# A change to a kernel

A Trainium2 kernel in Tile. Each change is traced through the code before it is run; then its result is given, and at the end why.

## The inputs

From the reference program:

~~~python
kernel_name = 'mk_conv_seq_d4_conv_nchw256_6ddeb5'
~~~

The reference program's inputs, by name, type and shape:

~~~text
x: float32 [16, 256, 28, 28]
L0_conv_weights: float32 [256, 256, 3, 3]
L0_conv_gamma: float32 [256]
L0_conv_beta: float32 [256]
L1_conv_a_move: float32 [256]
L1_conv_a_alpha1: float32 [256]
L1_conv_a_alpha2: float32 [256]
L1_conv_a_w: float32 [256, 256, 3, 3]
L1_conv_a_bn1: float32 [4, 256]
L1_conv_a_bn2: float32 [4, 256]
L1_conv_a_scale: float32 [256]
L1_conv_a_se_w1: float32 [32, 256]
L1_conv_a_se_b1: float32 [32]
L1_conv_a_se_w2: float32 [256, 32]
L1_conv_a_se_b2: float32 [256]
L1_conv_f_move: float32 [256]
L1_conv_f_alpha2: float32 [256]
L1_conv_f_w: float32 [256, 256]
L1_conv_f_bn1: float32 [4, 256]
L1_conv_f_bn2: float32 [4, 256]
L1_conv_f_scale: float32 [256]
L1_conv_f_se_w1: float32 [32, 256]
L1_conv_f_se_b1: float32 [32]
L1_conv_f_se_w2: float32 [256, 32]
L1_conv_f_se_b2: float32 [256]
L2_conv_w1: float32 [256, 256, 3, 3]
L2_conv_w2: float32 [256, 256, 3, 3]
L2_conv_g1: float32 [256]
L2_conv_b1: float32 [256]
L2_conv_g2: float32 [256]
L2_conv_b2: float32 [256]
L2_conv_g3: float32 [256]
L2_conv_b3: float32 [256]
L2_conv_a1: float32 [256]
L2_conv_a2: float32 [256]
L2_conv_a3: float32 [256]
L3_conv_Wq: float32 [64, 256]
L3_conv_Wk: float32 [64, 256]
L3_conv_Wv: float32 [64, 256]
L3_conv_Wp: float32 [256, 64]
~~~

## The kernel

This version passes the check below. Parts that the changes do not touch are left out, as marked.

~~~python
from contextlib import ExitStack
import concourse.bass as bass
import concourse.tile as tile
from concourse import mybir
from concourse.masks import make_identity
from concourse._compat import with_exitstack
F32 = mybir.dt.float32
FR = mybir.dt.float32r
BF16 = mybir.dt.bfloat16
I16 = mybir.dt.int16
I32 = mybir.dt.int32
AF = mybir.ActivationFunctionType
ALU = mybir.AluOpType
AX = mybir.AxisListType
ET = mybir.EngineType
PSUM = bass.MemoryType.PSUM
P = 128
B = 16
S = 28
N = S * S
HN = N // 2
HR = S // 2
K9 = 256 * 9
# ... lines 24 to 29 stand in the diff
VECS = (
    ["g0", "b0", "a_move", "a_alpha1", "a_alpha2"]
    + [f"a_bn1_{i}" for i in range(4)] + [f"a_bn2_{i}" for i in range(4)]
    + ["a_scale", "a_se_b2", "f_move", "f_alpha2"]
    + [f"f_bn1_{i}" for i in range(4)] + [f"f_bn2_{i}" for i in range(4)]
    + ["f_scale", "f_se_b2", "g1", "b1", "g2", "b2", "g3", "b3", "a1", "a2", "a3"]
)
@with_exitstack
def conv_seq_kernel(ctx: ExitStack, tc: tile.TileContext, d: dict, out: bass.AP):
    nc = tc.nc
    V, A, T = nc.vector, nc.scalar, nc.tensor
    const = ctx.enter_context(tc.tile_pool(name="const", bufs=1))
    wpool = ctx.enter_context(tc.tile_pool(name="wpool", bufs=1))
    small = ctx.enter_context(tc.tile_pool(name="small", bufs=3))
    xpool = ctx.enter_context(tc.tile_pool(name="xpool", bufs=1))
    dram = ctx.enter_context(tc.tile_pool(name="dram", bufs=1, space=bass.MemoryType.DRAM))
    vec = const.tile([P, len(VECS), 2], F32, name="vec")
    nc.sync.dma_start(out=vec, in_=d["vecs"])
    def pv(name):
# ... lines 49 to 70 stand in the diff
        V.tensor_tensor(o, a, b, op)
        return o
    def inv_std(name, var):
        v, r, t = vtile(name + "_v"), vtile(name + "_r"), vtile(name + "_t")
        V.tensor_scalar(v, var, EPS, None, ALU.add)
        A.activation(t, v, AF.Sqrt)
        V.reciprocal(r, t)
        tt(t, r, r, ALU.mult)
        tt(t, t, v, ALU.mult)
        V.tensor_scalar(t, t, -0.5, 1.5, ALU.mult, ALU.add)
        return tt(r, r, t, ALU.mult)
    def affine(name, inv, gamma, beta, mean):
        s, c = vtile(name + "_s"), vtile(name + "_c")
        tt(s, gamma, inv, ALU.mult)
        tt(c, mean, s, ALU.mult)
        tt(c, beta, c, ALU.subtract)
        return s, c
    def load_taps(pool, src, k, g, tag="st", bufs=2):
        st = pool.tile([P, 3, 256], F32, tag=tag, name="st", bufs=bufs)
        nc.sync.dma_start(out=st, in_=src[k, :, 3 * g:3 * g + 3, :])
        return st
    def packed_weights(pool, **kw):
# ... lines 93 to 100 stand in the diff
            n = chunks.index((k, g))
# ... lines 102 to 118 stand in the diff
                T.matmul(part[:, mo:mo + 1], lhsT=ab[:, mo * P:(mo + 1) * P], rhs=ones, start=True, stop=True)
            if k == 0 and g == 0:
                V.tensor_scalar(total, part, 1.0 / K9, None, ALU.mult)
            else:
                V.scalar_tensor_tensor(total, part, 1.0 / K9, total, ALU.mult, ALU.add)
        return [[lambda c=c, f=f: f(*c) for c in chunks] for f in (sign, add_up)]
    def both(first, second):
        def run(f, s):
            f()
            s()
        return [lambda f=f, s=s: run(f, s) for f, s in zip(first, second)]
    def split2(dsts, st):
# ... lines 131 to 167 stand in the diff
        m, v = vtile(name + "_m"), vtile(name + "_var")
        for k in range(2):
            mv = small.tile([P, 2], F32, tag="mv", name="mv")
            V.bn_aggr(mv, st[:, k].rearrange("p c s -> p (c s)"))
            V.tensor_copy(m[:, k:k + 1], mv[:, 0:1])
            V.tensor_copy(v[:, k:k + 1], mv[:, 1:2])
        return m, v
    def sign_bn(name, sf, m, v, gamma, beta):
        t = vtile(name + "_sv")
        tt(t, sf, sf, ALU.mult)
        tt(t, t, v, ALU.mult)
        r = inv_std(name, t)
        tt(r, r, sf, ALU.mult)
        return affine(name, r, gamma, beta, m)
    def combine(name, a, f, c=0.0):
# ... lines 183 to 189 stand in the diff
    x2d = [dram.tile([P, 2, N], F32, name=f"x2d_{b}") for b in range(B)]
    x2 = [None] * B
    def room_x2(b, pool=xpool, bufs=3):
        x2[b] = pool.tile([P, 2, N], F32, tag="x2", name=f"x2_{b}", bufs=bufs)
    def load_x2(b, *room):
        room_x2(b, *room)
        nc.sync.dma_start(out=x2[b], in_=x2d[b])
    with tc.tile_pool(name="ps_conv", bufs=3, space=PSUM) as psc, \
            tc.tile_pool(name="ps_sm", bufs=2, space=PSUM) as pss:
# ... lines 199 to 212 stand in the diff
                xs[b] = ph.tile([P, 2, N], F32, tag="xs", name=f"xs{b}", bufs=4)
                nc.sync.dma_start(out=xs[b], in_=d["x"][b])
# ... lines 215 to 234 stand in the diff
                st = ph.tile([P, 3, 256], F32, tag="st", name="st", bufs=2)
                nc.sync.dma_start(out=st, in_=d["w1"][k, :, c::3, :])
                V.tensor_scalar(st, st, -1.0, 1.0, ALU.max, ALU.min)
                a, s, m = (quarter(t)[:, 0:256] for t in ("t1", "up", "vp"))
                tt(a, st[:, 0, :], st[:, 2, :], ALU.add)
                tt(s, a, st[:, 1, :], ALU.add)
                tt(m, a, st[:, 1, :], ALU.subtract)
                for u, (w, f) in enumerate(((st[:, 0, :], 1.0), (s, 0.5), (m, 0.5), (st[:, 2, :], 1.0))):
                    hi, lo = (x[:, k, c, u, :] for x in w1)
                    A.activation(hi, w, AF.Copy, scale=f)
                    V.scalar_tensor_tensor(lo, w, f, hi.bitcast(F32), ALU.mult, ALU.subtract)
            def fw_step():
                st = ph.tile([P, 3, 256], F32, tag="st", name="stf", bufs=2)
# ... lines 248 to 275 stand in the diff
            zb1 = tt(vtile("zb1"), bi0, pv("a_move"), ALU.add)
            ra1, ra2, rf2 = (combine("r" + q, pv(q), -1.0, 1.0) for q in ("a_alpha1", "a_alpha2", "f_alpha2"))
            ns1, ns3, nc3, nbi0 = (combine(q, v, -1.0) for q, v in (("ns1", s1), ("ns3", s3), ("nc3", c3), ("nbi0", bi0)))
            zb2 = tt(vtile("zb2"), c2, pv("f_move"), ALU.add)
            mix_x, mix_y, mix_c, s24 = (const.tile([P, 2, 2], F32, name=n) for n in ("mix_x", "mix_y", "mix_c", "s24"))
            w_1, w_2, b_1 = (ph.tile(sh, F32, name=n) for sh, n in (([P, 2, P], "se1"), ([P, 256], "se2"), ([64, 1], "seb")))
            hidden = [ph.tile([P, 2], F32, name=f"hidden{i}") for i in range(3)]
            for t in (w_1, w_2, *hidden):
                nc.gpsimd.memset(t, 0.0)
            for g, (q, scale, shift, s_) in enumerate((("a", pv("a_scale"), bi0, s2), ("f", pv("f_scale"), c2, s4))):
                V.tensor_scalar(mix_x[:, g], scale, 1.0 / N, None, ALU.mult)
                V.tensor_scalar(mix_y[:, g], scale, -1.0 / N, 1.0 / N, ALU.mult, ALU.add)
                tt(mix_c[:, g], scale, shift, ALU.mult)
                V.tensor_copy(s24[:, g], s_)
                rows = slice(32 * g, 32 * g + 32)
                nc.sync.dma_start(out=w_1[:, :, rows], in_=d[f"se1_{q}"])
                nc.sync.dma_start(out=w_2[rows], in_=d[f"se2_{q}"])
                nc.sync.dma_start(out=b_1[rows], in_=d[f"seb_{q}"])
            def hidden_sums(p):
                ps = pss.tile([P, 2], F32, tag="sm", name="hid")
                for k in range(2):
                    T.matmul(ps, lhsT=w_1[:, k, :], rhs=p[:, :, k], start=(k == 0), stop=(k == 1))
                return [ps[32 * g:32 * g + 32, g:g + 1] for g in range(2)]
# ... lines 299 to 305 stand in the diff
                    sums[t] = [small.tile([P, 2, 2], F32, tag=q, name=f"{q}{t}", bufs=4) for q in ("sx", "sy")]
                    for g in range(2):
                        if not 0 <= t - 1 - g < B:
                            for v in sums[t]:
                                nc.gpsimd.memset(v[:, g], 0.0)
                return sums[t]
            def full(tag, name, bufs):
                return ph.tile([P, N], F32, tag=tag, name=name, bufs=bufs)
            def relu_neg(ap, bias=0.0, scale=-1.0):
                r = full("rn", "rn", 4)
                A.activation(r if len(ap.shape) == 2 else halves(r), ap, AF.Relu, bias=bias, scale=scale)
                return r
            def enter(b):
                sx = sums_of(b + 1)[0][:, 0]
                for k in range(2):
                    x = xs[b][:, k, :]
                    V.scalar_tensor_tensor(
                        x, ns[b][:, k, :], sc0[:, k:k + 1], x, ALU.mult, ALU.add, accum_out=sx[:, k:k + 1]
                    )
                    A.activation(inner(pads[b % 2], k), img(x), AF.Sign, bias=zb1[:, k:k + 1], saturate=False)
            def transform(b):
                rows = pads[b % 2].rearrange("p k (i two) c -> p k two i c", two=2)
                e, o = rows[:, :, 0], rows[:, :, 1]
                e0, e1, o0, o1 = e[:, :, 0:HR], e[:, :, 1:HR + 1], o[:, :, 0:HR], o[:, :, 1:HR + 1]
                terms = (
                    (e0, e1, ALU.subtract), (o0, e1, ALU.add), (e1, o0, ALU.subtract), (o0, o1, ALU.subtract)
                )
                for pair in ((1, 2), (0, 3)):
# ... lines 334 to 340 stand in the diff
                    r = relu_neg(x, nbi0[:, k:k + 1])
                    V.scalar_tensor_tensor(x, r, ra1[:, k:k + 1], x, ALU.mult, ALU.add)
            def conv(b, mo, u, ps):
                n = 0
                for k in range(2):
                    for w in w1:
                        for c in range(3):
# ... lines 348 to 354 stand in the diff
                            n += 1
            ys, us = {}, {}
            pairs = {}
            def conv_pair(b, mo, i, u):
                if i == 0:
                    pairs[b, mo, u > 0 and u < 3] = conv_ps()
                conv(b, mo, u, pairs[b, mo, u > 0 and u < 3][:, i, :HN])
            def sum_pair(b, mo):
                ps = pairs.pop((b, mo, True))
                t1, up, vp = quarter("t1"), quarter("up"), quarter("vp")
                A.activation(t1, ps[:, 0, :HN], AF.Identity, bias=c1[:, mo:mo + 1], scale=s1[:, mo:mo + 1])
                V.scalar_tensor_tensor(up, ps[:, 1, :HN], s1[:, mo:mo + 1], t1, ALU.mult, ALU.add)
                V.scalar_tensor_tensor(vp, ps[:, 1, :HN], ns1[:, mo:mo + 1], t1, ALU.mult, ALU.add)
                pairs[b, mo] = (up, vp)
            def rows_out(b, mo):
                ps = pairs.pop((b, mo, False))
                up, vp = pairs.pop((b, mo))
                y = full("yu", f"y{b}_{mo}", 6)
                ys[b, mo] = y
                two = y.rearrange("p (a two b) -> p two a b", two=2, b=S)
                for i, (t, s) in enumerate(((up, s1), (vp, ns1))):
                    V.scalar_tensor_tensor(
                        two[:, i], ps[:, i, :HN].rearrange("p (a b) -> p a b", b=S), s[:, mo:mo + 1],
                        t.rearrange("p (a b) -> p a b", b=S), ALU.mult, ALU.add,
                    )
                pairs[b, mo] = relu_neg(y)
            def prelu_out(b, mo):
                y = ys[b, mo]
                V.scalar_tensor_tensor(
                    y, pairs.pop((b, mo)), ra2[:, mo:mo + 1], y, ALU.mult, ALU.add,
                    accum_out=sums_of(b + 1)[1][:, 0, mo:mo + 1],
                )
            def gates_hidden(t):
                x, y = sums_of(t)
                p, r = (small.tile([P, 2, 2], F32, tag=f"g{i}", name=f"g{i}") for i in range(2))
                tt(p, x, mix_x, ALU.mult)
                tt(r, y, mix_y, ALU.mult)
                tt(p, p, r, ALU.add)
                h = hidden[t % 3]
                for g, ps in enumerate(hidden_sums(p)):
                    rows = slice(32 * g, 32 * g + 32)
                    A.activation(h[rows, g:g + 1], ps, AF.Relu, bias=b_1[rows])
                return h
            def gates(h):
                ps = pss.tile([P, 2, 2], F32, tag="sm", name="gate")
# ... lines 400 to 402 left out
                for i, b2 in enumerate((pv("a_se_b2"), pv("f_se_b2"))):
                    for k in range(2):
                        A.activation(g[:, i, k:k + 1], ps[:, k, i:i + 1], AF.Sigmoid, bias=b2[:, k:k + 1])
                return tt(g, g, s24, ALU.mult)
            z2 = [None] * B
            def branch1_a(b, g):
                for k in range(2):
                    y = ys[b, k]
                    A.activation(y, y, AF.Identity, bias=ones, scale=g[:, k:k + 1])
            def branch1_b(b):
                sv = sums_of(b + 2)[0][:, 1]
                room_x2(b)
                z2[b] = ph.tile([P, 2, N], FR, tag="z2", name=f"z2_{b}", bufs=1)
                for k in range(2):
                    v = x2[b][:, k, :]
                    V.scalar_tensor_tensor(
                        v, xs[b][:, k, :], bi0[:, k:k + 1], ys.pop((b, k)), ALU.add, ALU.mult,
                        accum_out=sv[:, k:k + 1],
                    )
                    A.activation(z2[b][:, k, :], v, AF.Sign, bias=zb2[:, k:k + 1])
            def conv1x1(b):
                for mo in range(2):
                    ps = conv_ps()
# ... lines 426 to 438 left out
            def unit_a(b):
                for mo in range(2):
                    m, ps = slice(mo, mo + 1), us[b, mo][:, :, :HN]
                    u = full("yu", f"u{b}_{mo}", 6)
                    if b == B - 1 and mo == 1:
                        V.tensor_scalar(halves(u), ps, s3[:, m], c3[:, m], ALU.mult, ALU.add)
                    else:
                        A.activation(halves(u), ps, AF.Identity, bias=c3[:, m], scale=s3[:, m])
                    us[b, mo] = (u, relu_neg(ps, nc3[:, m], ns3[:, m]))
            def unit_b(b):
                su = sums_of(b + 2)[1][:, 1]
                for mo in range(2):
                    u, r = us[b, mo]
                    V.scalar_tensor_tensor(
                        u, r, rf2[:, mo:mo + 1], u, ALU.mult, ALU.add, accum_out=su[:, mo:mo + 1]
                    )
            def branch2(b, g):
                for k in range(2):
                    v = x2[b][:, k, :]
                    V.scalar_tensor_tensor(v, us.pop((b, k))[0], g[:, k:k + 1], v, ALU.mult, ALU.add)
                    for i in range(2):
                        V.bn_stats(stats[:, k, 2 * b + i, :], v[:, i * HN:(i + 1) * HN])
                nc.gpsimd.dma_start(out=x2d[b], in_=x2[b])
            w2a = [packed_weights(wpool, tag="wa"), None]
            steps = both(*sign_weights(ph, w2a, d["w2a"], sf1, pss, spare_dve=True))[:5]
            enter(0)
            transform(0)
            for b in range(B + 2):
                now, one, two, ahead = b < B, 0 <= b - 1 < B, 0 <= b - 2 < B, b + 1 < B
                if now:
                    for i, u in enumerate((1, 2)):
# ... lines 470 to 495 left out
                if b + 2 < B:
                    load_x(b + 2, True)
# ... lines 498 to 504 left out
                if now:
                    sum_pair(b, 1)
                    for i, u in enumerate((0, 3)):
# ... lines 508 to 514 left out
                    prelu_out(b, 1)
                if b >= 2 and steps:
                    steps.pop(0)()
        ppool = ctx.enter_context(tc.tile_pool(name="ppool", bufs=1))
        pt = [ppool.tile([P, 2, N], F32, name=f"p_{b}") for b in range(B)]
# ... lines 520 to 576 stand in the diff
            tt(bg3, bg3, cc, ALU.add)
            A.activation(small.tile([P, 2], F32, tag="mv", name="e"), sg3, AF.Exp, scale=0.0)
    wqk = const.tile([P, 2, P], F32, name="wqk")
    wv = const.tile([P, 2, 64], F32, name="wv")
    wp = const.tile([P, 256], F32, name="wp")
# ... lines 582 to 585 left out
    va = [const.tile([MC, NC_, P], F32, tag=f"pad{i}", name=f"va{i}") for i in range(2)]
    for i in range(2):
        nc.gpsimd.memset(va[i][:, :, 64:P], 1.0)
    worst = const.tile([P, 4 * B], F32, name="worst")
    nc.gpsimd.memset(worst, 0.0)
    xd = [dram.tile([P, 2, N], F32, name=f"xd_{b}") for b in range(B)]
    finish = (sg3, bg3, pt, x2d, x2, load_x2, xd)
    attend_unshifted(tc, d, out, wqk, wv, wp, va, worst, pv, finish)
    w1_, ok, flag = (small.tile([P, 1], t, name=n) for t, n in ((F32, "w1_"), (F32, "ok"), (I32, "flag")))
    V.tensor_reduce(w1_, worst, AX.X, ALU.add)
    V.tensor_scalar(ok, w1_, LIMIT, None, ALU.is_le)
    with tc.tile_pool(name="ps_ok", bufs=1, space=PSUM) as pool:
        count = pool.tile([P, 1], F32, name="count")
        T.matmul(count[0:1, :], lhsT=ok, rhs=ones, start=True, stop=True)
        V.tensor_scalar(flag[0:1, :], count[0:1, :], -1.0, float(P), ALU.mult, ALU.add)
    again = nc.values_load(flag[0:1, 0:1], min_val=0, max_val=P)
    with tc.If(again > 0):
# ... lines 603 to 605 left out
def halves(ap):
    return ap.rearrange("p (h n) -> p h n", h=2)
def project_v(nc, pool, v_, x, wv):
    ps = two_banks(pool, "mi")
# ... lines 610 to 615 left out
    nc.scalar.copy(v_[:, :, 0:64], ps[:MC, 0, :NC_ * 64].rearrange("p (c r) -> p c r", r=64))
@with_exitstack
def attend_unshifted(ctx, tc, d, out, wqk, wv, wp, va, worst, pv, finish):
    nc = tc.nc
    V, A, T = nc.vector, nc.scalar, nc.tensor
    sg3, bg3, x, x2d, x2, load_x2, xd = finish
    ph = ctx.enter_context(tc.tile_pool(name="ph3", bufs=1))
    pssc = ctx.enter_context(tc.tile_pool(name="ps_sc", bufs=2, space=PSUM))
# ... lines 624 to 626 left out
    ones = ph.tile([MC, 64], F32, name="ones64")
    nc.gpsimd.memset(ones, 1.0)
    na3 = ph.tile([P, 2], F32, name="na3")
    V.tensor_scalar(na3, pv("a3"), -1.0, 1.0, ALU.mult, ALU.add)
    def buf(name, bufs, dt=F32, shape=(P, 2, HN)):
        return ph.tile(list(shape), dt, tag=name, name=name, bufs=bufs)
    def one_bank(pool, tag):
        return pool.tile([P, 512], F32, tag=tag, name=tag)
    def finish_a(b, n=slice(0, N)):
        for k in range(2):
            v = x[b][:, k, n]
            A.activation(v, v, AF.Identity, bias=bg3[:, k:k + 1], scale=sg3[:, k:k + 1])
            if b < 3:
                V.tensor_tensor(v, v, x2[b][:, k, n], ALU.add)
        if b >= 3:
            nc.gpsimd.dma_start(out=x[b], in_=x2d[b], accum_op=ALU.add)
    def finish_b(b, n=slice(0, N)):
        for k in range(2):
            if n.start == 0:
                rls[k] = buf(f"rl{k}", 1, shape=(P, N))
            A.activation(rls[k][:, n], x[b][:, k, n], AF.Relu, scale=-1.0)
    def finish_c(b, n=slice(0, N)):
        for k in range(2):
            v = x[b][:, k, n]
            V.scalar_tensor_tensor(v, rls[k][:, n], na3[:, k:k + 1], v, ALU.mult, ALU.add)
        if n.stop == N:
# ... lines 653 to 655 left out
    def queries_keys(b):
        ps = two_banks(psmi, "mi")
        q, k_ = qs[b], ks[b] = buf("q", 2, shape=(P, HN)), buf("k", 2)
# ... lines 659 to 664 left out
        A.copy(k_[64:P], ps[64:P, :, :HN])
        for h in range(2):
            A.copy(q[64 * h:64 * h + 64], ps[0:64, h, :HN])
        V.tensor_copy(k_[0:64], ps[64:P, :, :HN])
    es, sums = {}, {}
    def scores(b, c):
        ps, k_ = two_banks(pssc, "sc"), ks[b].rearrange("p h n -> p (h n)")
        for h in range(2):
            rows = slice(64 * h, 64 * h + 64)
            T.matmul(
                ps[:MC, h, :HN], lhsT=k_[rows, c * MC:(c + 1) * MC], rhs=qs[b][rows], start=True, stop=True
            )
        e = es[b, c] = buf("es", 7, shape=(MC, 2, HN))
        A.activation(e, ps[:MC, :, :HN], AF.Exp, scale=0.125)
    def sum_up(b, *cs):
        for c in cs:
            late, e = c > 3, es[b, c]
            if c in (1, 5):
                sums[b, late] = buf(f"sum{c}", 2, shape=(MC, 2, HN))
# ... lines 684 to 696 left out
    os, dns = [None] * B, [None] * B
    def take_values(b, n=slice(0, HN)):
        if n.start == 0:
            os[b] = (buf("o", 2, shape=(P, HN)), buf("r", 2, shape=(P, HN)))
        A.copy(os[b][0][:, n], avs[b][:, n])
    def denominators(b):
        dns[b] = one_bank(pssm, "sm")
        parts = [sums[b, False], sums[b, True], es[b, NC_ - 1]] if b == B - 1 else [sums[b, True]]
        for i, e in enumerate(parts):
            side_by_side(dns[b], ones, e, i == 0, i == len(parts) - 1)
# ... lines 707 to 716 stand in the diff
            for k in range(2):
                T.matmul(
                    ps[:MC, c * 64:(c + 1) * 64], lhsT=x[b][:, k, c * MC:(c + 1) * MC], rhs=wv[:, k, :],
                    start=(k == 0), stop=(k == 1),
                )
        A.copy(va[b % 2][:, :, 0:64], ps[:MC, :NC_ * 64].rearrange("p (c r) -> p c r", r=64))
    def project(b, mo, ps=None, n=slice(0, HN)):
        ps = ps or two_banks(psmi, "mi")
        for h in range(2):
            rows = slice(64 * h, 64 * h + 64)
            T.matmul(
                ps[:, h, n], lhsT=wp[rows, mo * P:(mo + 1) * P], rhs=os[b][0][rows, n], start=True, stop=True
            )
        v = halves(x[b][:, mo, :])[:, :, n]
        V.tensor_tensor(v, ps[:, :, n], v, ALU.add)
    def store(b, mo=slice(0, 2)):
        nc.sync.dma_start(out=out[b][:, mo], in_=x[b][:, mo])
    for b in range(3):
        load_x2(b)
    for h in range(2):
        for step in (finish_a, finish_b, finish_c):
            step(0, slice(h * HN, h * HN + HN))
# ... lines 739 to 744 left out
    with tc.manual_schedule(engines={ET.PE, ET.Activation, ET.DVE, ET.Pool}):
        for b in range(B):
            last = b == B - 1
            if b > 1:
                project(b - 2, 0)
            scores(b, 1)
            sum_up(b, 1)
            scores(b, 2)
            if b > 0:
# ... lines 754 to 766 stand in the diff
                if b > 0:
                    sum_all(b - 1)
            if b + 2 < B:
                finish_c(b + 2)
            scores(b, 4)
            scores(b, 5)
            if b > 1:
                project(b - 2, 1)
                store(b - 2)
# ... lines 776 to 781 stand in the diff
                denominators(b - 1)
                invert(b - 1)
            scores(b, 6)
            if last:
                project(b - 1, 0)
# ... lines 787 to 790 left out
            if last:
                project(b - 1, 1)
                store(b - 1)
            else:
                take_values(b)
                if b > 0:
                    normalize(b - 1)
        b = B - 1
        denominators(b)
        pss = [two_banks(pssc, "sc") for mo in range(2)]
        parts = [slice(0, HN // 2), slice(HN // 2, HN)]
        for n in parts:
            take_values(b, n)
# ... lines 804 to 809 stand in the diff
            store(b, slice(mo, mo + 1))
@with_exitstack
def attend_shifted(ctx, tc, d, out, wqk, wv, wp, va, xd):
    nc = tc.nc
    V, A, T = nc.vector, nc.scalar, nc.tensor
    ph = ctx.enter_context(tc.tile_pool(name="ph4", bufs=1))
    pssc = ctx.enter_context(tc.tile_pool(name="ps_sc", bufs=2, space=PSUM))
    psav = ctx.enter_context(tc.tile_pool(name="ps_av", bufs=1, space=PSUM))
    psmi = ctx.enter_context(tc.tile_pool(name="ps_mi", bufs=1, space=PSUM))
    ident = ph.tile([P, P], F32, name="ident")
    make_identity(nc, ident)
    qk = [ph.tile([65, 2, N], F32, name=f"qk{i}") for i in range(2)]
# ... lines 822 to 824 left out
    x2 = [None] * B
    def load(b):
        x2[b] = ph.tile([P, 2, N], F32, tag="x", name=f"x_{b}", bufs=5)
        nc.sync.dma_start(out=x2[b], in_=xd[b])
    def qkv(b):
        q, k_, v_ = qa[b % 2], ka[b % 2], va[b % 2]
        ps = two_banks(psmi, "mi")
        for k in range(2):
            for h in range(2):
                T.matmul(
                    ps[:, h, :HN], lhsT=wqk[:, k, :], rhs=x2[b][:, k, h * HN:(h + 1) * HN],
                    start=(k == 0), stop=(k == 1),
                )
        A.copy(halves(q[0:64, :]), ps[0:64, :, :HN])
        V.tensor_copy(halves(k_[0:64, :]), ps[64:P, :, :HN])
        project_v(nc, psmi, v_, x2[b], wv)
    def row_max(b):
        q, k_ = qa[b % 2], ka[b % 2]
        nm = ph.tile([MC, NC_], F32, tag="nm", name="nm", bufs=2)
# ... lines 844 to 852 left out
    def put_max(b, nm):
        q = qa[b % 2]
        ps = two_banks(psav, "av")
# ... lines 856 to 860 left out
        A.copy(q[64:65, 0:4 * MC], ps[64:65, 0, 0:4 * MC])
        V.tensor_copy(q[64:65, 4 * MC:N], ps[64:65, 1, 0:3 * MC])
    def attend(b):
# ... lines 864 to 866 left out
        def scores(c):
# ... lines 868 to 873 left out
            es[c] = ph.tile([MC, 2, HN], F32, tag="es", name="es", bufs=3)
            A.activation(es[c], ps[:MC, :, :HN], AF.Exp, scale=0.125)
# ... lines 876 to 883 left out
        r = ph.tile([64, 2, HN], F32, tag="r", name="r", bufs=1)
        o = ph.tile([64, 2, HN], F32, tag="o", name="o", bufs=1)
        V.reciprocal(r, av[64:P, :, :HN])
        V.tensor_tensor(o, av[0:64, :, :HN], r, ALU.mult)
        return o
    def project(b, o):
        for mo in range(2):
# ... lines 891 to 895 left out
            x = halves(x2[b][:, mo, :])
            V.tensor_tensor(x, ps[:, :, :HN], x, ALU.add)
        nc.sync.dma_start(out=out[b], in_=x2[b])
# ... lines 899 to 913 left out
def kernel(**inputs):
# ... lines 915 to 921 left out
    def rows(w):
        return w.reshape(w.shape[0], 2, P).transpose(2, 1, 0)
# ... lines 924 to 926 left out
    for v in VECS:
# ... lines 928 to 932 left out
        cols.append(a if i is None else a[i])
    arrays = {
        "x": get("x").reshape(B, 2, P, N).transpose(0, 2, 1, 3),
        "vecs": np.stack([c.reshape(2, P).T for c in cols], axis=1),
        "w0": taps(get("L0_conv_weights")),
        "w1": taps(get(L1 + "a_w")),
        "fw": rows(get(L1 + "f_w")),
        "w2a": taps(get(L2 + "w1")),
        "w2b": taps(get(L2 + "w2")),
        "wqk": np.concatenate([rows(get(L3 + "Wq")), rows(get(L3 + "Wk"))], axis=2),
        "wv": rows(get(L3 + "Wv")),
        "wp": get(L3 + "Wp").T,
    }
    for q in ("a", "f"):
        arrays[f"se1_{q}"] = rows(get(f"{L1}{q}_se_w1"))
# ... lines 948 to 951 left out
    for name, a in arrays.items():
        a = np.ascontiguousarray(a)
        feed[f"in_{name}_dram"] = a
        d[name] = nc.dram_tensor(f"in_{name}_dram", a.shape, mybir.dt.from_np(a.dtype), kind="ExternalInput").ap()
# ... lines 956 to 961 left out
~~~

## The check

Each version is built for the chip and then run in the instruction-level simulator with its race detector on. The run must end, and the outputs must be finite and agree with the reference within bounds. A version can fail by a data race, a semaphore race, a deadlock, NaN or inf, wrong values, a read of memory that it has not written, or a refusal by the build. The simulator fills memory that was never written with NaN and refuses most reads of bytes that still belong to an earlier tile. Tile gives a tile its slot at its first write; tiles of one tag take their slots in the order in which the code first writes them, while other ready work may be reordered; a deadlock over slots is found when the kernel is built. The race detector takes semaphore waits and drains, with what follows from them, as order. Queue order serves between TensorE's matmuls and transposes, except in the row-tile case below; on another engine it does not order a compute instruction's write after an earlier compute instruction's read, whatever the distance. It also counts as data races, when nothing orders them, two engines on one PSUM bank and 32-partition quadrant, reads included; two matmuls from different row tiles of one tiling mode into one bank and quadrant; and two Pool instructions in which different Q7 cores both read or both write the same 16 partitions, the cores being counted from each operand's start partition. A wait on an engine's compute instruction covers its earlier compute instructions. Most reads of SBUF or PSUM bytes last written under another tensor's name are refused, padding included.

## Change 1, to the kernel above

~~~diff
--- before.py
+++ after.py
@@ -24,6 +24,11 @@
 MC = 112
 NC_ = N // MC
 EPS = 1e-5
+BR = 16
+BN = BR * S
+NBLK = B * (S + 1) // BR
+RING = 3
+RROWS = RING * (S + 1)
 PACK = 4095.0
 ROUND = 1.5 * 2**23
 LIMIT = 1e18
@@ -49,22 +54,15 @@
         return vec[:, VECS.index(name), :]
     ones = const.tile([P, 1], F32, name="ones")
     nc.gpsimd.memset(ones, 1.0)
-    pads = [const.tile([P, 2, S + 2, S + 2], BF16, tag=f"pad{i}", name=f"pad{i}") for i in range(2)]
-    for p in pads:
-        nc.gpsimd.memset(p, 0.0)
-    def float_pads(pool, tag):
-        ps = [pool.tile([P, 2, S + 2, S + 2], FR, tag=f"{tag}{i}", name=f"fpad{i}") for i in range(2)]
-        for p in ps:
-            nc.gpsimd.memset(p.bitcast(F32), 0.0)
-        return ps
+    def ring_tile(pool, tag):
+        t = pool.tile([P, 2, RROWS + BR + 2, S + 2], FR, tag=tag, name="ring")
+        nc.gpsimd.memset(t[:, :, 0::S + 1, :].bitcast(F32), 0.0)
+        for c in (0, S + 1):
+            nc.gpsimd.memset(t[:, :, :, c:c + 1].bitcast(F32), 0.0)
+        return t
     CHUNKS = [(k, g) for g in range(3) for k in range(2)]
-    eye = wpool.tile([P, P], F32, tag="wa", name="eye")
-    make_identity(nc, eye)
     unpack = [wpool.tile([P, P], FR, name=f"unpack{i}") for i in range(2)]
-    for u, f in zip(unpack, (-PACK, 1.0)):
-        V.tensor_scalar(u, eye, f, None, ALU.mult)
     rounding = const.tile([P, 1], F32, name="rounding")
-    nc.gpsimd.memset(rounding, ROUND)
     def vtile(name):
         return const.tile([P, 2], F32, name=name)
     def tt(o, a, b, op):
@@ -93,8 +91,9 @@
         return pool.tile([P, 5, 3, P], FR, name="wpk", **kw)
     def plain_weights(pool, **kw):
         return pool.tile([P, 3, 256], FR, name="wpl", **kw)
-    def sign_weights(pool, dst, src, total, acc, stage=("st", 2), spare_dve=False):
+    def sign_weights(pool, dst, src, total, acc, stage=("st", 2), spare_dve=False, tmp=None, ab_tag="rn"):
         chunks = CHUNKS
+        tmp = tmp or pool
         sts = {}
         def sign(k, g):
             st = sts[k, g] = load_taps(pool, src, k, g, *stage)
@@ -102,17 +101,18 @@
             if n == 5:
                 A.activation(dst[1], st, AF.Sign, saturate=False)
                 return
-            sg = pool.tile([P, 3, 256], BF16, tag="t1", name="sg", bufs=2)
+            sg = tmp.tile([P, 3, 256], BF16, tag="t1", name="sg", bufs=2)
             A.activation(sg, st, AF.Sign, saturate=False)
             V.scalar_tensor_tensor(dst[0][:, n], sg[:, :, P:], PACK, sg[:, :, 0:P], ALU.mult, ALU.add)
         def add_up(k, g):
             st = sts.pop((k, g))
-            ab = pool.tile([P, 256], F32, tag="ab", name="ab", bufs=2)
             if spare_dve:
+                ab = st[:, 0, :]
                 A.activation(st, st, AF.Abs)
-                nc.gpsimd.tensor_tensor(ab, st[:, 0, :], st[:, 1, :], ALU.add)
+                nc.gpsimd.tensor_tensor(ab, ab, st[:, 1, :], ALU.add)
                 nc.gpsimd.tensor_tensor(ab, ab, st[:, 2, :], ALU.add)
             else:
+                ab = tmp.tile([P, 256], F32, tag=ab_tag, name="ab", bufs=4 if ab_tag == "rn" else 2)
                 V.tensor_reduce(ab, st.rearrange("p t o -> p o t"), AX.X, ALU.add, apply_absolute_value=True)
             part = acc.tile([P, 2], F32, tag="sm", name="sumabs")
             for mo in range(2):
@@ -131,37 +131,69 @@
         V.tensor_scalar(st, st, -1.0, 1.0, ALU.max, ALU.min)
         A.copy(dsts[0], st)
         tt(dsts[1], st, dsts[0].bitcast(F32), ALU.subtract)
-    def sign_conv(pss, pad, w, temp):
-        def product(ps, h, lhsT, n, t, start, stop, again=False):
+    def sign_layer(ring, w, temp, sign, post, steps):
+        pss = [None] * NBLK
+        bs = [None] * NBLK
+        def product(j, mo, lhsT, n, t, start, stop, again=False):
             k, g = CHUNKS[n]
             r, c = divmod(3 * g + t, 3)
+            r += BR * j % RROWS
             T.matmul(
-                ps[:, h, :HN].rearrange("p (a b) -> p a b", b=S), lhsT=lhsT,
-                rhs=pad[:, k, r + h * HR:r + h * HR + HR, c:c + S], start=start, stop=stop,
-                skip_group_check=again,
+                pss[j][:, mo, :BN].rearrange("p (a b) -> p a b", b=S), lhsT=lhsT,
+                rhs=ring[:, k, r:r + BR, c:c + S], start=start, stop=stop, skip_group_check=again,
             )
-        bs = [None, None]
-        for h in range(2):
+        def packed(j):
+            pss[j] = conv_ps()
             for n in range(5):
                 for t in range(3):
-                    product(pss[0], h, w[0][:, n, t, :], n, t, n + t == 0, n + t == 6)
-            r, bs[h] = temp("t1"), temp("up", FR)
-            A.activation(r, pss[0][:, h, :HN], AF.Identity, bias=rounding, scale=1.0 / PACK)
-            V.tensor_scalar(bs[h], r, -ROUND, None, ALU.add)
-        for h in range(2):
+                    product(j, 0, w[0][:, n, t, :], n, t, n + t == 0, n + t == 6)
+            r, bs[j] = temp("t1"), temp("up", FR)
+            A.activation(r, pss[j][:, 0, :BN], AF.Identity, bias=rounding, scale=1.0 / PACK)
+            V.tensor_scalar(bs[j], r, -ROUND, None, ALU.add)
+        def plain(j):
             for mo in range(2):
                 for t in range(3):
-                    product(pss[mo], h, w[1][:, t, mo * P:(mo + 1) * P], 5, t, mo == 1 and t == 0, False, mo == 0)
-        for h in range(2):
+                    product(j, mo, w[1][:, t, mo * P:(mo + 1) * P], 5, t, mo == 1 and t == 0, False, mo == 0)
             for mo in range(2):
                 T.matmul(
-                    pss[mo][:, h, :HN], lhsT=unpack[mo], rhs=bs[h], start=False, stop=True,
-                    skip_group_check=(mo == 0),
+                    pss[j][:, mo, :BN], lhsT=unpack[mo], rhs=bs[j], start=False, stop=True, skip_group_check=(mo == 0)
                 )
+        count = 0
+        def parts(j):
+            nonlocal count
+            at, out = BR * j, []
+            while at < BR * (j + 1):
+                i, r0 = divmod(at, S + 1)
+                r1 = min(S, r0 + BR * (j + 1) - at)
+                if r1 > r0:
+                    out.append((count, i, r0, r1, (at - BR * j) * S))
+                    count += 1
+                at += max(r1 - r0, 1) if r0 < S else 1
+            return out
+        def sign_image(i):
+            at = i % RING * (S + 1) + 1
+            for r0, r1 in ((0, BR + 1), (BR + 1, S)) if i == 0 else ((0, S),):
+                sign(i, slice(r0, r1), lambda k: ring[:, k, at + r0:at + r1, 1:S + 1])
+            if i and i % RING == 0:
+                sign(i, slice(0, BR + 1), lambda k: ring[:, k, RROWS + 1:RROWS + BR + 2, 1:S + 1])
+        done = 0
+        with tc.manual_schedule(engines={ET.PE, ET.Activation, ET.DVE}):
+            for j in range(NBLK + 1):
+                if j == 0:
+                    sign_image(0)
+                if j < NBLK:
+                    packed(j)
+                if j > 0:
+                    plain(j - 1)
+                    post(j - 1, pss[j - 1], parts(j - 1))
+                while done + 1 < B and (j == 0 if done + 1 < RING else (done + 1 - RING) * (S + 1) + S <= BR * j - 1):
+                    done += 1
+                    sign_image(done)
+                if j >= 2 and steps:
+                    steps.pop(0)()
+        assert done == B - 1 and not steps
     def inner(pad, k, r0=0, r1=S):
         return pad[:, k, 1 + r0:1 + r1, 1:S + 1]
-    def row_parts(first):
-        return ((0, HR + 1), (HR + 1, S)) if first else ((0, S),)
     def img(ap):
         return ap.rearrange("p (a b) -> p a b", b=S)
     def mean_var(name, st):
@@ -183,7 +215,8 @@
         v = vtile(name)
         V.tensor_scalar(v, a, f, c, ALU.mult, ALU.add)
         return v
-    stats = const.tile([P, 2, 2 * B, 6], F32, name="stats")
+    PARTS = NBLK + B - 1
+    stats = const.tile([P, 2, PARTS, 6], F32, name="stats")
     sf0, sf1, sf2 = vtile("sf0"), vtile("sf1"), vtile("sf2")
     w0 = [packed_weights(wpool, tag="wa"), None]
     n0d = [dram.tile([P, 2, N], I16, name=f"n0d_{b}") for b in range(B)]
@@ -199,14 +232,13 @@
         def conv_ps():
             return psc.tile([P, 2, 512], F32, tag="cv", name="cv")
         idle = const.tile([P, 512], BF16, name="idle")
-        nc.gpsimd.memset(idle[:, 2:], 0.0)
         def keep_busy(v, n):
             A.copy(idle[:, 0:2], v)
             ps = pss.tile([P, 512], F32, tag="sm", name="unused")
             for _ in range(n):
                 T.matmul(ps, lhsT=idle[:, 0:P], rhs=idle, start=True, stop=True)
         with tc.tile_pool(name="ph1", bufs=1) as ph:
-            pads0 = float_pads(ph, "vs")
+            ring = ring_tile(ph, "vs")
             w0[1] = plain_weights(ph, tag="z2", bufs=1)
             xs, ns = [None] * B, [None] * B
             def load_x(b, integers=False):
@@ -215,20 +247,32 @@
                 if integers:
                     ns[b] = ph.tile([P, 2, N], I16, tag="n", name=f"n{b}", bufs=2)
                     nc.sync.dma_start(out=ns[b], in_=n0d[b])
-            def sign0(b):
-                for r in row_parts(b == 0):
-                    for k in range(2):
-                        A.activation(
-                            inner(pads0[b % 2], k, *r), img(xs[b][:, k, :])[:, r[0]:r[1]], AF.Sign, saturate=False
-                        )
-            def quarter(tag, dt=F32):
-                return ph.tile([P, HN], dt, tag=tag, name=tag, bufs=2)
+            def sign0(b, rows, out):
+                for k in range(2):
+                    A.activation(out(k), img(xs[b][:, k, :])[:, rows], AF.Sign, saturate=False)
+                if rows.stop == S and b + 3 < B:
+                    load_x(b + 3)
+            def temp(tag, dt=F32):
+                return ph.tile([P, BN], dt, tag=tag, name=tag, bufs=2)
+            def quarter(tag):
+                return temp(tag)[:, 0:HN]
             signs, sums_ = sign_weights(ph, w0, d["w0"], sf0, pss, ("yu", 6))
             load_x(0)
-            sign0(0)
-            for s in signs:
-                s()
+            for i in range(3):
+                signs[i]()
             load_x(1)
+            for i in range(3, 6):
+                signs[i]()
+            load_x(2)
+            eye = ph.tile([P, P], F32, tag="rn", name="eye", bufs=4)
+            make_identity(nc, eye)
+            for u, f in zip(unpack, (-PACK, 1.0)):
+                begun = V.tensor_scalar(u, eye, f, None, ALU.mult).ins
+            nc.gpsimd.memset(rounding, ROUND)
+            nc.gpsimd.memset(idle[:, 2:], 0.0)
+            pads = [const.tile([P, 2, S + 2, S + 2], BF16, tag=f"pad{i}", name=f"pad{i}") for i in range(2)]
+            for p in pads:
+                nc.gpsimd.memset(p, 0.0)
             w1 = [ph.tile([P, 2, 3, 4, 256], FR, name=f"w1_{i}") for i in range(2)]
             fw = [ph.tile([P, 2, 256], FR, name=f"fw_{i}") for i in range(2)]
             def w1_step(k, c):
@@ -248,28 +292,25 @@
                 nc.sync.dma_start(out=st[:, 0:2, :], in_=d["fw"])
                 split2(fw, st[:, 0:2, :])
             steps = [lambda k=k, c=c: w1_step(k, c) for k in range(2) for c in range(3)] + [fw_step] + sums_
-            for b in range(B):
-                if b + 1 < B:
-                    sign0(b + 1)
-                if b + 2 < B:
-                    load_x(b + 2)
-                n = ph.tile([P, 2, N], I16, tag="n", name=f"n{b}", bufs=2)
-                pss_ = [conv_ps() for mo in range(2)]
-                sign_conv(pss_, pads0[b % 2], w0, quarter)
-                for mo, ps in enumerate(pss_):
-                    for h in range(2):
-                        V.bn_stats(stats[:, mo, 2 * b + h, :], ps[:, h, :HN])
-                    A.copy(halves(n[:, mo, :]), ps[:, :, :HN])
-                nc.gpsimd.dma_start(out=n0d[b], in_=n)
-                if b >= 2 and steps:
-                    steps.pop(0)()
+            def post0(j, ps, parts):
+                for at, b, r0, r1, p0 in parts:
+                    n = (r1 - r0) * S
+                    if r0 == 0:
+                        ns[b] = ph.tile([P, 2, N], I16, tag="n", name=f"n{b}", bufs=2)
+                    for mo in range(2):
+                        V.bn_stats(stats[:, mo, at, :], ps[:, mo, p0:p0 + n])
+                    A.copy(ns[b][:, :, r0 * S:r1 * S], ps[:, :, p0:p0 + n])
+                    if r1 == S:
+                        nc.gpsimd.dma_start(out=n0d[b], in_=ns[b])
+            sign_layer(ring, w0, temp, sign0, post0, steps)
             load_x(0, True)
             load_x(1, True)
-            s1, c1 = affine("abn1", inv_std("abn1", pv("a_bn1_3")), pv("a_bn1_0"), pv("a_bn1_1"), pv("a_bn1_2"))
-            s2, c2 = affine("abn2", inv_std("abn2", pv("a_bn2_3")), pv("a_bn2_0"), pv("a_bn2_1"), pv("a_bn2_2"))
-            s3, c3 = affine("fbn1", inv_std("fbn1", pv("f_bn1_3")), pv("f_bn1_0"), pv("f_bn1_1"), pv("f_bn1_2"))
-            s4, c4 = affine("fbn2", inv_std("fbn2", pv("f_bn2_3")), pv("f_bn2_0"), pv("f_bn2_1"), pv("f_bn2_2"))
-            cc = tt(vtile("cc"), c2, c4, ALU.add)
+            with tc.issue_after(begun):
+                s1, c1 = affine("abn1", inv_std("abn1", pv("a_bn1_3")), pv("a_bn1_0"), pv("a_bn1_1"), pv("a_bn1_2"))
+                s2, c2 = affine("abn2", inv_std("abn2", pv("a_bn2_3")), pv("a_bn2_0"), pv("a_bn2_1"), pv("a_bn2_2"))
+                s3, c3 = affine("fbn1", inv_std("fbn1", pv("f_bn1_3")), pv("f_bn1_0"), pv("f_bn1_1"), pv("f_bn1_2"))
+                s4, c4 = affine("fbn2", inv_std("fbn2", pv("f_bn2_3")), pv("f_bn2_0"), pv("f_bn2_1"), pv("f_bn2_2"))
+                cc = tt(vtile("cc"), c2, c4, ALU.add)
             m0, v0 = mean_var("l0", stats)
             keep_busy(m0, 16)
             sc0, bi0 = sign_bn("l0", sf0, m0, v0, pv("g0"), pv("b0"))
@@ -299,7 +340,7 @@
             for g, h in enumerate(hidden_sums(mix_c)):
                 rows = slice(32 * g, 32 * g + 32)
                 tt(b_1[rows], h, b_1[rows], ALU.add)
-            vs = [ph.tile([P, 4, 2, HR, S + 2], FR, tag=f"vs{i}", name=f"vs{i}") for i in range(2)]
+            vs = ph.tile([P, 2, 4, 2, HR, S + 2], FR, tag="vs", name="vs")
             sums = {}
             def sums_of(t):
                 if t not in sums:
@@ -334,7 +375,7 @@
                     for k in range(2) if b == 0 else (slice(0, 2),):
                         for u in pair:
                             x, y, op = terms[u]
-                            tt(vs[b % 2][:, u, k], x[:, k], y[:, k], op)
+                            tt(vs[:, b % 2, u, k], x[:, k], y[:, k], op)
             def residual(b):
                 for k in range(2):
                     x = xs[b][:, k, :]
@@ -348,7 +389,7 @@
                             T.matmul(
                                 ps.rearrange("p (a b) -> p a b", b=S),
                                 lhsT=w[:, k, c, u, mo * P:(mo + 1) * P],
-                                rhs=vs[b % 2][:, u, k, :, c:c + S],
+                                rhs=vs[:, b % 2, u, k, :, c:c + S],
                                 start=(n == 0),
                                 stop=(n == 11),
                             )
@@ -520,57 +561,49 @@
         with tc.tile_pool(name="ph2", bufs=1) as ph:
             w2b = [packed_weights(ph, tag="wb"), plain_weights(ph, tag="wbl")]
             w2a[1] = plain_weights(ph, tag="wal")
-            pads2 = float_pads(ph, "fpad")
+            ring = ring_tile(ph, "ring")
             def temp(tag, dt=F32):
-                return ph.tile([P, HN], dt, tag=tag, name=tag, bufs=2)
-            rest = [x[5] for x in sign_weights(ph, w2a, d["w2a"], sf1, pss, ("r", 3))]
+                return ph.tile([P, BN], dt, tag=tag, name=tag, bufs=2)
+            rest = [x[5] for x in sign_weights(ph, w2a, d["w2a"], sf1, pss, ("r", 2), ab_tag="ab")]
             rest[0]()
-            m, v = mean_var("l2a", stats)
+            m, v = mean_var("l2a", stats[:, :, 0:2 * B])
             keep_busy(m, 9)
             sg1, bg1 = affine("l2a", inv_std("l2a", v), pv("g1"), pv("b1"), m)
             order = [B - 3, B - 2, B - 1] + list(range(B - 3))
-            def sign2(i, x, scale, bias):
-                for r in row_parts(i == 0):
-                    for k in range(2):
-                        A.activation(
-                            inner(pads2[i % 2], k, *r), img(x[:, k, :])[:, r[0]:r[1]], AF.Sign,
-                            bias=bias[:, k:k + 1], scale=scale[:, k:k + 1], saturate=False,
-                        )
-            def sign2a(i):
-                sign2(i, x2[order[i]], sg1, bg1)
-                if 3 <= i + 2 < B:
-                    load_x2(order[i + 2])
+            def sign2(x, scale, bias, rows, out):
+                for k in range(2):
+                    A.activation(
+                        out(k), img(x[:, k, :])[:, rows], AF.Sign,
+                        bias=bias[:, k:k + 1], scale=scale[:, k:k + 1], saturate=False,
+                    )
+            for b in order[3:]:
+                x2[b] = pt[b]
+                nc.sync.dma_start(out=x2[b], in_=x2d[b])
             r1, r2 = combine("r1", pv("a1"), -1.0, 1.0), combine("r2", pv("a2"), -1.0, 1.0)
-            def conv2(i, b, w, beta):
-                pss_ = [conv_ps() for mo in range(2)]
-                sign_conv(pss_, pads2[i % 2], w, temp)
-                for mo, ps in enumerate(pss_):
-                    r = ph.tile([P, 2, HN], F32, tag="r", name="r", bufs=3)
-                    p = halves(pt[b][:, mo, :])
-                    last = i == B - 1 and mo == 1
-                    for h in (slice(0, 1), slice(1, 2)) if last else (slice(0, 2),):
-                        A.activation(r[:, h], ps[:, h, :HN], AF.Relu, scale=-1.0)
-                        V.scalar_tensor_tensor(
-                            p[:, h], r[:, h], beta[:, mo:mo + 1], ps[:, h, :HN], ALU.mult, ALU.add
-                        )
-                        for j in range(h.start, h.stop):
-                            V.bn_stats(stats[:, mo, 2 * b + j, :], p[:, j, :])
-            steps = [rest[1]] + both(*sign_weights(ph, w2b, d["w2b"], sf2, pss, ("r", 3)))
-            sign2a(0)
-            for i in range(B):
-                if i + 1 < B:
-                    sign2a(i + 1)
-                conv2(i, order[i], w2a, r1)
-                if i >= 2 and steps:
-                    steps.pop(0)()
+            def post2(order, beta):
+                def post(j, ps, parts):
+                    r = ph.tile([P, 2, BN], F32, tag="r", name="r", bufs=2)
+                    for mo in (slice(0, 1), slice(1, 2)) if j == NBLK - 1 else (slice(0, 2),):
+                        A.activation(r[:, mo], ps[:, mo, :BN], AF.Relu, scale=-1.0)
+                    for at, i, r0, r1, p0 in parts:
+                        n = (r1 - r0) * S
+                        for mo in range(2):
+                            p = pt[order[i]][:, mo, r0 * S:r1 * S]
+                            V.scalar_tensor_tensor(
+                                p, r[:, mo, p0:p0 + n], beta[:, mo:mo + 1], ps[:, mo, p0:p0 + n], ALU.mult, ALU.add
+                            )
+                            V.bn_stats(stats[:, mo, at, :], p)
+                return post
+            steps = [rest[1]] + both(*sign_weights(xpool, w2b, d["w2b"], sf2, pss, ("x2", 3), tmp=ph, ab_tag="ab"))
+            sign_layer(
+                ring, w2a, temp, lambda i, rows, out: sign2(x2[order[i]], sg1, bg1, rows, out), post2(order, r1), steps
+            )
             m, v = mean_var("l2b", stats)
             keep_busy(m, 9)
             sg2, bg2 = sign_bn("l2b", sf1, m, v, pv("g2"), pv("b2"))
-            sign2(0, pt[0], sg2, bg2)
-            for b in range(B):
-                if b + 1 < B:
-                    sign2(b + 1, pt[b + 1], sg2, bg2)
-                conv2(b, b, w2b, r2)
+            sign_layer(
+                ring, w2b, temp, lambda i, rows, out: sign2(pt[i], sg2, bg2, rows, out), post2(range(B), r2), []
+            )
             m, v = mean_var("l2c", stats)
             keep_busy(m, 16)
             sg3, bg3 = sign_bn("l2c", sf2, m, v, pv("g3"), pv("b3"))
@@ -707,10 +740,12 @@
     def invert(b, n=slice(0, HN)):
         V.reciprocal(os[b][1][:, n], dns[b][:, n])
     def normalize(b, n=slice(0, HN)):
-        (o, r), i = os[b], 4 * b + 2 * (n.start > 0)
+        o, r = os[b]
         V.tensor_tensor(o[:, n], o[:, n], r[:, n], ALU.mult)
-        for j, t in enumerate((dns[b], r)):
-            A.activation(buf("junk", 1, shape=(P, HN))[:, n], t[:, n], AF.Copy, accum_out=worst[:, i + j:i + j + 1])
+    def watch(b, n=slice(0, HN)):
+        for j, t in enumerate((dns[b], os[b][1])):
+            i = 4 * b + 2 * (n.start > 0) + j
+            A.activation(buf("junk", 1, shape=(P, HN))[:, n], t[:, n], AF.Copy, accum_out=worst[:, i:i + 1])
     def project_v(b):
         ps = one_bank(pssm, "sm")
         for c in range(NC_):
@@ -754,13 +789,12 @@
                 sum_up(b - 1, 6)
             scores(b, 3)
             sum_up(b, 2, 3)
+            if b > 1:
+                watch(b - 2)
             if b + 2 < B:
                 finish_b(b + 2)
             if last:
                 sum_all(b - 1)
-                denominators(b - 1)
-                invert(b - 1)
-                normalize(b - 1)
             else:
                 queries_keys(b + 1)
                 project_v(b + 1)
@@ -776,6 +810,11 @@
             sum_up(b, 5)
             if b + 3 < B:
                 finish_a(b + 3)
+            if last:
+                denominators(b - 1)
+                invert(b - 1)
+                normalize(b - 1)
+                watch(b - 1)
             for c in range(4):
                 values(b, c)
             if b > 0 and not last:
@@ -804,6 +843,7 @@
         for n in parts:
             invert(b, n)
             normalize(b, n)
+            watch(b, n)
             for mo in range(2):
                 project(b, mo, pss[mo], n)
         for mo in range(2):
~~~

### Trace

1. The diff, in order.
 - Constants: BR=16, BN=448, NBLK=16*29//16=29, RING=3, RROWS=87.
 - `ring_tile` replaces two pads per layer; `eye`, `rounding` and `pads` move later.
 - `sign_weights`: `ab` becomes `st[:, 0, :]` or a tile of tag `ab_tag`.
 - `sign_conv` becomes `sign_layer`: blocks of 16 rows, tags "cv", "t1", "up".
 - `stats` becomes `[P, 2, PARTS, 6]` with `PARTS = NBLK + B - 1`.
 - Phase 1: `sign0`, `post0`, tags "n", "xs", "rn"; the affine vectors go under `tc.issue_after(begun)`; `vs` becomes one tile.
 - Phase 2: ring, `post2`, `pt` used as load target, w2b staging in xpool tag "x2".
 - Attention: `watch` split out of `normalize`, and the last trip reordered.

2. Ring geometry. The rows are 87+16+2=105. The memset `0::S + 1` zeroes rows 0, 29, 58 and 87, and columns 0 and 29 are zeroed everywhere. Image i lies at rows i%3*29+1 onward; an image with i%3==0, i>0 also gets rows 88..104. A block reads from `BR * j % RROWS`, at most 86, with tap row 2 and 16 rows: last row 103. Does a block read an unwritten row? Block 0 reads 0..17, which image 0's first sign covers (rows 1..17). Block 5 starts at 80 and reads to 97; image 3's copy supplies 88..104, and image 3 is signed at j=2, since (3-3)*29+28=28 <= 31. No gap on a first pass.

3. Overwriting. Image 3 reuses slot 0 at j=2, after `plain(1)`; image 0's outputs end at row 27, in block 1. Image 6 needs 115 <= 16j-1, so j=8, after `plain(7)`, which holds rows 112..127. Image 15 needs 376 <= 16j-1, j=24, and is first read at block 27. Block 28 starts at 448%87=13 and reads to 30; row 30 is stale but written, and feeds only junk row 463. These write-after-read pairs sit in traced access patterns, so Tile puts in the waits. The assert holds: `done` reaches 15, and 28 pops serve 13 or 7 steps.

4. PSUM. `cv` has 3 slots of two banks, `sm` has 2 of one: 8 banks. Blocks j and j-1 are live together; j-3 was read by `post` earlier. Each mo has its own bank of 448 of 512 words. In bank 0, start occurs at n+t==0 only; `plain` accumulates there with start False. In bank 1, start occurs at `mo == 1 and t == 0`. As the Trainium skill says of PSUM, a start clears the bits of its whole bank on the quadrants its output touches, and no second group is open in that bank. Closed.

5. Tag "up" with 2 slots: `bs[j]`, `bs[j-1]` and the step's `s`. Could the new order block? If `bs[j+1]` must wait for `plain(j)`, that PE work needs `bs[j]`, the weights, the ring rows and `pss[j]`, while the matmuls of `packed(j+1)` need no "up". No cycle. "xs" with 4 slots: load i+3 follows the sign of image i, which leaves i to i+3 live. The extra sign of image 3 stops at row 17 and issues no second load.

6. Space. The ring is 25200 bytes; `vs` stays 26880 in phase 1. In phase 2 the ring adds 10800 over the two pads, and "r" shrinks from 9408 to 7168. `pt` 100352, xpool 18816, wpool about 8.7 KB, phase 2 about 55 KB and const near 18 KB give about 201 KB, more than 5 KiB under the 208 KiB that the SBUF page leaves. No refusal shows.

7. `stats`: who writes its columns? The index `at` is `count` from `parts`, starting at 0 for each layer. PARTS is 29+15=44. By hand:
 - j=0: at=0, r0=0, r1=16: one part, count 0.
 - j=1: rows 16..27 of image 0 (count 1); at=28 gives r0=28, no part; at=29 gives image 1 rows 0..2 (count 2), p0=364, ending at 448.
 - j=9: at=144; 144=4*29+28, so r0=28 and no part; at=145 gives image 5 rows 0..14. One part.
 - j=28: 448=15*29+13, rows 13..27; row 463 is junk. One part.
 A block therefore yields two parts only if its junk row is strictly inside it.

8. Do the 44 columns all get an entry? Count blocks touched per image by rows 29i..29i+27:
 - i=0: 0-1, 2. i=1: 1-3, 3. i=2: 3-5, 3. i=3: 5-7, 3.
 - i=4: 116..143, blocks 7-8, 2. i=5: 145..172, blocks 9-10, 2.
 - i=6: 3. i=7: 3. i=8: 3. i=9: 3.
 - i=10: 290..317, blocks 18-19, 2. i=11: 3. i=12: 3. i=13: 3. i=14: 3.
 - i=15: 435..462, blocks 27-28, 2.
 The sum is 11+4+12+2+12+2=43. Cross-check: junk rows 29i+28 modulo 16 run through every residue once; residue 15 (i=15) and residue 0 (i=4) split nothing, so 29+14=43. The formula allowed for the last image but not for image 4, whose junk row opens block 9. Written columns are 0..42.

9. Who reads column 43? `m0, v0 = mean_var("l0", stats)` passes the whole tile, and `V.bn_aggr(mv, st[:, k].rearrange("p c s -> p (c s)"))` reads all 44*6 words for both k. Does anything fill it first? `stats` is made by `const.tile` with no memset, and the phase-1 code up to that call is printed: only `V.bn_stats(stats[:, mo, at, :], ...)` writes it. `branch2` writes columns up to 31 and comes later. The l2a call is limited to `stats[:, :, 0:2 * B]`, whereas l0, l2b and l2c are not. The read reaches 24 bytes per partition and per half that no instruction ever wrote.

10. Remaining places, briefly. `ab` in `st` on Pool is same-partition, and Tile puts in the waits. `x2[b] = pt[b]` is signed before `post2` overwrites that image. The xpool staging waits for images signed at j=0. `watch` reads `dns` and `r` after `invert`; the slot count of `sm` there is in left-out lines. All of these follow the l0 aggregation.

11. Weighing. The unwritten column is met on every schedule, at the first `bn_aggr`, before any later suspicion. Its content is the NaN fill, which would also spread through `m0` to the outputs, but the cause and first event is the read of memory never written. The forecast is a failure at that read.

Verdict before the run: it reads memory that it has not written, or goes out of bounds (chance of passing: 4 in 100).

### Result

The version read memory that it had not written, or went out of bounds.

~~~text
RuntimeError: Attempt to read data for sbuf tensor stats_76 (id: 11) accessed memory that's partially uninitialized
~~~

## Trying a fix

Steps 8 and 9 found this fault. The tensor `stats_76` is the tile `stats`: `parts` hands out 43 columns, `PARTS` makes 44, and `bn_aggr` in the l0 call reads the unwritten column 43. The fix makes the tile hold exactly 43; filling the spare column would leave a false entry instead.

~~~diff
--- before.py
+++ after.py
@@ -216,5 +216,5 @@
         V.tensor_scalar(v, a, f, c, ALU.mult, ALU.add)
         return v
-    PARTS = NBLK + B - 1
+    PARTS = NBLK + B - 2
     stats = const.tile([P, 2, PARTS, 6], F32, name="stats")
     sf0, sf1, sf2 = vtile("sf0"), vtile("sf1"), vtile("sf2")
~~~

With 29 + 16 - 2 = 43 columns, every one is written by `post0` before the l0 aggregation and again by each `post2` layer; `branch2` needs only 32. Space shrinks slightly. What remains is a fault that the early stop hid: the aggregation over parts of unequal length or the moved `watch` calls in attention. The ring and tag orders recounted show none, so a pass is likely. Chance of passing: 84 in 100.

The patched version passed the check.

The pass confirms that 43 columns cover everything `mean_var` reads, also in the l2b and l2c calls, which share the tile; the patched version was not run on a chip. This cures the fault: it adds no order and gives up no part of the change, only a column with no writer. The first try's remark that filling the spare column "would leave a false entry" is not tested: no run filled it, and no printed line shows how `bn_aggr` weighs such an entry.

## Why change 1 failed

The rule that decides is that, in most reads, every word an instruction reads must have been written first. It comes from the check, whose simulator fills unwritten memory with NaN. Before the change, `stats` had `2 * B` columns and the index `2 * b + h` reached each one, so width and writers agreed by construction.

A chip could be harmed too: by the code, `bn_aggr` would read leftover SBUF words, and they could enter `m0` and `v0`, hence `sc0` and `bi0`. That is not run.

The trace in hindsight. The forecast was right. Step 8 decided the case by counting the blocks that each image touches and cross-checking with the separator residues; step 9 carried the missing column to the first `bn_aggr`. Both hold.

The first run confirms the unwritten read. The patched version's pass shows that, in the simulator, the ring rows bring no second fault. Step 6 leaned on estimates such as "const near 18 KB", and step 10 noted that the `sm` slot count in attention stands in left-out lines; the pass shows the outcome there, not those figures.

To carry over. When a change sizes a tile by a formula and fills it by a running counter, run the counter over all trips, including those where a boundary falls exactly on a block edge, and compare it with the width that is read.
